# A change to a kernel

A Trainium2 kernel in raw Bass for eight cores. Each change is traced through the code before it is run; then its result is given, and at the end why.

## The inputs

From the reference program:

~~~python
kernel_name = 'mk_seq_preln_d2_jaxref_1024_8b3606'
~~~

The reference program's inputs, by name, type and shape, before any split over the cores:

~~~text
L0_attn_x: float32 [8, 2048, 1024]
L0_attn_Wq: float32 [1024, 1024]
L0_attn_bq: float32 [1024]
L0_attn_Wk: float32 [1024, 1024]
L0_attn_bk: float32 [1024]
L0_attn_Wv: float32 [1024, 1024]
L0_attn_bv: float32 [1024]
L0_attn_Wo: float32 [1024, 1024]
L0_attn_bo: float32 [1024]
L0_attn_decay_params: float32 [16, 2]
L0_attn_mix_weights: float32 [16, 2]
L0_ffn_weight: float32 [1024, 1024]
L0_ffn_bias: float32 [1024]
L1_attn_Wq: float32 [1024, 1024]
L1_attn_bq: float32 [1024]
L1_attn_Wk: float32 [1024, 1024]
L1_attn_bk: float32 [1024]
L1_attn_Wv: float32 [1024, 1024]
L1_attn_bv: float32 [1024]
L1_attn_Wo: float32 [1024, 1024]
L1_attn_bo: float32 [1024]
L1_attn_ln_gamma: float32 [1024]
L1_attn_ln_beta: float32 [1024]
L1_ffn_w_gate: float32 [2816, 1024]
L1_ffn_w_up: float32 [2816, 1024]
L1_ffn_w_down: float32 [1024, 2816]
~~~

## The kernel

This version passes the check below. Parts that the changes do not touch are left out, as marked.

~~~python
import numpy as np
import ml_dtypes
from contextlib import ExitStack
import concourse.bass as bass
import concourse.mybir as mybir
from concourse.bass_utils import run_bass_kernel_spmd
F32 = mybir.dt.float32
BF16 = mybir.dt.bfloat16
F16 = mybir.dt.float16
AF = mybir.ActivationFunctionType
ALU = mybir.AluOpType
AX = mybir.AxisListType
BFNP = ml_dtypes.bfloat16
T = 2048
D = 1024
NT = T // 128
NC = D // 128
NH = 16
NHP = 8
LNEPS = 1e-5
NI = 22
I_DIM = 2816
SB_LOW, SB_END = 16512, 229344
ND = 11
DN_AT = SB_END - (NI * D + 2 * NC * I_DIM) * 2
WG_AT = DN_AT + ND * D * 2
DN2_AT = WG_AT + NC * I_DIM * 2
WU_AT = DN2_AT + (NI - ND) * D * 2
class Space:
    def __init__(self, nc, prefix, at):
        self.nc, self.prefix, self.at = nc, prefix, at
    def __call__(self, name, shape, dtype):
        size = int(np.prod(shape[1:])) * mybir.dt.size(dtype)
        t = self.nc.alloc_sbuf_tensor_at(self.prefix + name, shape, dtype, offset=self.at)
        self.at += (size + 31) // 32 * 32
        assert self.at <= SB_END, (self.prefix + name, self.at)
        return t
class Tally:
    def __init__(self, nc, name):
        self.sem = nc.alloc_semaphore(name)
        self.n = 0
    def up(self):
        self.n += 1
        return 1
class Common:
    def __init__(self, nc):
        sp = Space(nc, "c_", SB_LOW)
# ... lines 48 to 66 stand in the diff
        self.w_loaded = nc.alloc_semaphore("ffn_weights_in")
        self.w_turned = nc.alloc_semaphore("ffn_weights_turned")
def layer_norm_stats(v, x, lst, c, bn, mean_var):
    for i in range(2):
        v.bn_stats(lst[:, c + 6 * i:c + 6 * i + 6], x[:, i * 512:(i + 1) * 512]).then_inc(bn.sem, bn.up())
# ... lines 72 to 76 left out
def block_scales(v, dv, xg, bm, nblk, qmax, eps):
    v.wait_ge(dv.sem, dv.n)
    v.tensor_reduce(bm[:, 0:nblk].unsqueeze(2), xg, AX.X, ALU.max,
                    apply_absolute_value=True).then_inc(dv.sem, dv.up())
# ... lines 81 to 88 left out
def quant_fp6(v, dv, x_ap, out_ap, scr, nblk, done, blk=32):
    W = nblk * blk
    bm, q = scr["bm"], scr["q8"]
# ... lines 92 to 102 left out
    v.tensor_tensor(qg, xg, rb, ALU.mult, saturate=False).then_inc(dv.sem, dv.up())
# ... lines 104 to 107 left out
class Prep:
    def __init__(self, nc, nm, at, jobs, slab, quant, blk):
        sb = Space(nc, nm, at)
        self.units = [(w, s, c, s0, ww) for w, s, nch, width, ww in jobs
                      for c in range(nch) for s0 in range(0, width, ww)]
# ... lines 113 to 115 left out
        self.scr["bm"] = sb("bm", [128, 3 * slab // blk], F32)
# ... lines 117 to 120 left out
        self.stored = [nc.alloc_semaphore(f"{nm}stored{i}") for i in range(2)]
    def load(self, sp, i):
        w, s, c, s0, ww = self.units[i]
        if i >= 2:
            sp.wait_ge(self.quantised, i - 1)
        sp.dma_start(out=self.wch[i % 2][:, 0:ww],
                     in_=w.ap()[c * 128:(c + 1) * 128, s0:s0 + ww]).then_inc(self.loaded[i % 2], 16)
    def sync_units(self, sp, a, b):
        if a == 0:
            self.load(sp, 0)
        for i in range(a, min(b, len(self.units))):
            if i + 1 < len(self.units):
                self.load(sp, i + 1)
            w, s, c, s0, ww = self.units[i]
            sp.wait_ge(self.quantised, i + 1)
            sp.dma_start(out=s.ap()[c * 128:(c + 1) * 128, s0:s0 + ww],
                         in_=self.wqb[i % 2][:, 0:ww]).then_inc(self.stored[i % 2], 16)
# ... lines 138 to 147 left out
    def sync_end(self, sp):
        n = len(self.units)
        sp.wait_ge(self.stored[0], 16 * ((n + 1) // 2))
        sp.wait_ge(self.stored[1], 16 * (n // 2))
class Prep4:
    def __init__(self, nc, nm, at, jobs):
        sb = Space(nc, nm, at)
        self.units = [(w, s, c, s0, ww) for w, s, nch, width, ww in jobs
                      for c in range(nch) for s0 in range(0, width, ww)]
# ... lines 157 to 159 left out
        self.bm = [sb(f"bm{i}", [128, 192], F32) for i in range(2)]
# ... lines 161 to 163 left out
        self.stored = [nc.alloc_semaphore(f"{nm}stored{i}") for i in range(4)]
        self.step = [nc.alloc_semaphore(f"{nm}lane_steps{i}") for i in range(2)]
        self.quantised = nc.alloc_semaphore(nm + "quantised")
    def load(self, sp, i):
        w, s, c, s0, ww = self.units[i]
        if i >= 4:
            sp.wait_ge(self.quantised, i - 3)
        sp.dma_start(out=self.wch[i % 4][:, 0:ww],
                     in_=w.ap()[c * 128:(c + 1) * 128, s0:s0 + ww]).then_inc(self.loaded[i % 4], 16)
    def sync_units(self, sp, turn, nturn, first):
        n = len(self.units)
        for i in range(3):
            self.load(sp, i)
        for i in range(n):
            if i + 3 < n:
                self.load(sp, i + 3)
            w, s, c, s0, ww = self.units[i]
            sp.wait_ge(self.quantised, i + 1)
            sp.dma_start(out=s.ap()[c * 128:(c + 1) * 128, s0:s0 + ww],
                         in_=self.wqb[i % 4][:, 0:ww]).then_inc(self.stored[i % 4], 16)
# ... lines 184 to 190 stand in the diff
            sp.wait_ge(self.stored[b], 16 * len(range(b, len(self.units), 4)))
    def lane(self, v, lane):
        for u in range(lane, len(self.units), 2):
            ww = self.units[u][4]
            nb, k, sem = ww // 16, 7 * (u // 2), self.step[lane]
            y, q, mag, bm, x = self.y[lane], self.q[lane], self.mag[lane], self.bm[lane], self.wch[u % 4]
# ... lines 197 to 201 left out
            v.tensor_reduce(bm[:, 0:nb].unsqueeze(2), xg, AX.X, ALU.max, apply_absolute_value=True).then_inc(sem, 1)
# ... lines 203 to 237 left out
def advance(steps, n):
    for _ in range(n):
        next(steps, None)
def build_fused():
    nc = bass.Bass("TRN2", target_bir_lowering=False)
    x0 = nc.dram_tensor("x", [T, D], F32, kind="ExternalInput")
    y = nc.dram_tensor("y", [T, D], F32, kind="ExternalOutput")
    x2 = nc.dram_tensor("xs2", [T, D], F32, kind="Internal")
    x3 = nc.dram_tensor("xs3", [T, D], F32, kind="Internal")
    def attn_dram(layer, pre):
# ... lines 248 to 254 stand in the diff
            d["gtab"] = nc.dram_tensor(pre + "gtab", [NH, NG], F16, kind="Internal")
        else:
# ... lines 257 to 259 left out
    dA = attn_dram(0, "a0_")
    f0_w = nc.dram_tensor("f0_w", [D, D], F32, kind="ExternalInput")
    f0_b = nc.dram_tensor("f0_b_row", [1, D], F32, kind="ExternalInput")
    f0_stg = nc.dram_tensor("f0_stg", [D, D], BF16, kind="Internal")
    dC = attn_dram(1, "a1_")
    f1_wg = nc.dram_tensor("f1_wg", [I_DIM, D], F32, kind="ExternalInput")
    f1_wu = nc.dram_tensor("f1_wu", [I_DIM, D], F32, kind="ExternalInput")
    f1_wd = nc.dram_tensor("f1_wd", [D, I_DIM], F32, kind="ExternalInput")
    stg_g = nc.dram_tensor("f1_stg_g", [I_DIM, D], BF16, kind="Internal")
    stg_u = nc.dram_tensor("f1_stg_u", [I_DIM, D], BF16, kind="Internal")
    stg_d = nc.dram_tensor("f1_stg_dn", [D, I_DIM], BF16, kind="Internal")
    cm = Common(nc)
    prep = Prep(nc, "p0_", cm.wo_at, [(f0_w, f0_stg, NC, D, D)], D, quant_fp6, 32)
    heads(nc, dv, "a0_", 0, cm, dA, x0, prep)
    rows0(nc, cm, dA, dC, x0, x2, f0_stg, f0_b)
    prep = Prep4(nc, "p1_", SB_END - 42 * 1024, [(f1_wd, stg_d, NC, I_DIM, 704), (f1_wg, stg_g, NI, D, D),
# ... lines 276 to 284 left out
def heads(nc, dv, pre, layer, cm, dram, x_d, prep):
    ctx = ExitStack()
    sb = Space(nc, pre, cm.rest)
    def ps(name, shape, dtype=F32):
        return ctx.enter_context(nc.psum_tensor(pre + name, shape, dtype))
    def sem(name):
        return nc.alloc_semaphore(pre + name)
# ... lines 292 to 313 stand in the diff
    psS = [ps("psS0", [128, 1024]), ps("psS1", [128, 1024])]
    pA, pB, pj = [ps("pA0", [128, 512]), ps("pA1", [128, 512])], ps("pB", [128, 512]), ps("pj", [128, 512])
    ptr = [pA[0].bitcast(BF16), pB.bitcast(BF16)]
    def pqk(i):
        return pA[1] if i < 8 and i % 2 else pj
    c_in = sem("consts_in")
# ... lines 320 to 328 stand in the diff
        vp, ve = sem("v_projected"), sem("v_copied")
        mk = sem("masked")
        dm_in, dist_in = sem("decays_in"), sem("dist_in")
        mix_v, mix_a = sem("mix_vector"), sem("mix_scalar")
# ... lines 333 to 344 stand in the diff
            if hp < 2 and layer == 1:
                continue
            if hp >= 2:
                g.wait_ge(qk, 8 * (hp - 1))
            for j, src in enumerate((dram["wqT"], dram["wkT"])):
# ... lines 350 to 359 stand in the diff
        for h2 in range(2):
            h = 2 * hp + h2
            sp.dma_start(out=emask[hp % 2][:, h2 * 4096:h2 * 4096 + 3968],
                         in_=bass.AP(dram["gtab"], h * NG, [[1, 128], [1, 3968]])).then_inc(em_in[hp % 2], 16)
    def sync_heads(sp):
        def load_x(t):
            if t >= 4:
                sp.wait_ge(u_s, t - 3)
            sp.dma_start(out=xt[t % 4], in_=x_d.ap()[t * 128:(t + 1) * 128, :]).then_inc(x_in[t % 4], 16)
        if layer == 0:
            load_x(0)
            sp.dma_start(out=eye[:], in_=cm.eye_d.ap()).then_inc(eye_in, 16)
# ... lines 372 to 381 stand in the diff
            sp.wait_ge(g_v, 4)
            sp.dma_start(out=dram["gtab"].ap(), in_=gtab).then_inc(tab_out, 16)
# ... lines 384 to 389 stand in the diff
                sp.dma_start(out=cm.wdT[1][:, n * D:(n + 1) * D], in_=prep.units[0][1].ap()[:, c * 128:(c + 1) * 128],
                             transpose=True).then_inc(cm.w_loaded, 16)
            prep.sync_units(sp, turn, NI - ND, 4 * NC)
            prep.sync_end(sp)
    def vector_heads(v):
# ... lines 395 to 407 left out
        def table(k):
            cw = min(1024, NG - 1024 * k)
            v.wait_ge(g_a, 2 * k + 2)
            v.tensor_tensor(gtab[:, 1024 * k:1024 * k + cw], gtmp[0][:, 0:cw], gtmp[1][:, 0:cw], ALU.add).then_inc(g_v, 1)
        def stats(t):
            v.wait_ge(x_in[t % 4], 16 * (t // 4 + 1))
            if t >= 2:
                v.wait_ge(u_s, t - 1)
            layer_norm_stats(v, xt[t % 4], lst, (t % 2) * 16, cm.bn, mv_s)
        def normalise(t):
            c0 = (t % 2) * 16
            v.wait_ge(rstd_s, t + 1)
            if t >= 2:
# ... lines 421 to 431 stand in the diff
            units = prep.vector_units(v, dv, 0, len(prep.units))
            stats(0)
            for t in range(NT):
# ... lines 435 to 458 stand in the diff
            if hp >= 2:
                v.wait_ge(sc, 64 * (hp - 1))
            v.tensor_scalar(qkb[j][hp % 2][:, ts * 512:(ts + 1) * 512], pqk(i)[:],
                            (bq, bk)[j][:, hp:hp + 1], None, ALU.add).then_inc(qe, 1)
        if layer == 0:
            for g in range(NSTEP):
                hp, qb, kc = g // 64, g // 16 % 4, g % 16
                if g % 64 == 0:
                    v.wait_ge(em_in[hp % 2], 32 * (hp // 2 + 1))
                c0 = (T - 1) + qb * 512 - kc * 128
                m3 = msk[g % NM][:].rearrange("p (h w) -> p h w", h=2)
                p3 = psS[g % 2][:].rearrange("p (h w) -> p h w", h=2)
                em = emask[hp % 2][:]
# ... lines 472 to 474 left out
                    v.wait_ge(ex, g - NM + 1)
                v.tensor_tensor(m3, p3, e3, ALU.mult).then_inc(mk, 1)
# ... lines 477 to 483 stand in the diff
            for h in range(64):
                advance(units, 2)
                if h % 2 == 0 and h >= 2:
                    weigh(h // 2 - 1)
                advance(units, 8)
                if h < 56:
                    qk_copy(8 + h)
            for _ in units:
                pass
        weigh(31)
    def scalar_heads(s):
# ... lines 495 to 501 left out
        def u_copy(t):
            s.wait_ge(tr, t + 1)
            s.activation(out=u_fm[:].rearrange("p (c w) -> p c w", c=NC)[:, :, t * 128:(t + 1) * 128],
                         in_=ptr[t % 2][:].rearrange("p (c w) -> p c w", c=NC), func=AF.Identity,
                         bias=np.float32(0.0)).then_inc(cp, 1)
        def qk_copy(i):
            hp, (j, ts) = i // 8, GROUPS[i % 8]
            s.wait_ge(qk, i + 1)
            if hp >= 2:
                s.wait_ge(sc, 64 * (hp - 1))
            s.activation(out=qkb[j][hp % 2][:, ts * 512:(ts + 1) * 512], in_=pqk(i)[:], func=AF.Identity,
                         bias=(bq, bk)[j][:, hp:hp + 1]).then_inc(qe, 1)
        def table(k):
            cw = min(1024, NG - 1024 * k)
            if k == 0:
                s.wait_ge(dist_in, 16)
            else:
                s.wait_ge(g_v, k)
# ... lines 520 to 532 stand in the diff
                    s.activation(out=dm[:, 2:4], in_=dm[:, 2:4], func=AF.Exp).then_inc(mix_a, 1)
                if t == 6:
                    s.wait_ge(mix_v, 6)
                    s.activation(out=dm[:, 2:4], in_=dm[:, 2:4], func=AF.Ln).then_inc(mix_a, 1)
# ... lines 537 to 543 stand in the diff
        def recip(b):
            s.wait_ge(pvd, 16 * (b + 1))
            s.activation(out=lsum[:], in_=pB[:], func=AF.Ln).then_inc(lnd, 1)
            s.wait_ge(lnd, b + 1)
            if b:
                s.wait_ge(at, b)
            s.activation(out=rec[:], in_=lsum[:], func=AF.Exp, scale=np.float32(-1.0)).then_inc(rc, 1)
        for g in range(NSTEP):
            if g >= NE:
                s.wait_ge(pvd, g - NE + 1)
            if layer == 0:
                s.wait_ge(mk, g + 1)
# ... lines 556 to 565 left out
    def tensor_heads(pe):
        def transposes(t):
            if t == 0:
                pe.wait_ge(eye_in, 16)
            pe.wait_ge(u_s, t + 1)
            if t >= 2:
                pe.wait_ge(cp, t - 1)
            for c in range(NC):
                inst = pe.transpose(ptr[t % 2][:, c * 128:(c + 1) * 128], ubf[t % 2][:, c * 128:(c + 1) * 128], eye[:])
            inst.then_inc(tr, 1)
        def v_project(t):
            if t == 0:
                pe.wait_ge(wv_in, 16)
            pe.wait_ge(cp, t + 1)
            if t >= 2:
                pe.wait_ge(ve, t - 1)
            for half in range(2):
                for c in range(NC):
                    inst = pe.matmul(psS[t % 2][:, half * 512:(half + 1) * 512],
                                     u_fm[:, c * T + t * 128:c * T + (t + 1) * 128],
                                     wv[:, c * D + half * 512:c * D + half * 512 + 512], start=(c == 0), stop=(c == NC - 1))
            inst.then_inc(vp, 1)
        def qk_project(i, c):
            hp, (j, ts) = i // 8, GROUPS[i % 8]
            if c == 0:
                if i % 8 == 0:
                    pe.wait_ge(w_in[hp % 2], 32 * (layer * NHP // 2 + hp // 2 + 1))
# ... lines 593 to 596 left out
            w0, u = j * D + c * 128, u_fm[:, c * T + ts * 512:c * T + (ts + 1) * 512]
            pe.matmul(pqk(i)[0:64, :], wqk[hp % 2][:, w0:w0 + 64], u, start=(c == 0), stop=(c == NC - 1),
                      tile_position=(0, 0))
            inst = pe.matmul(pqk(i)[64:128, :], wqk[hp % 2][:, w0 + 64:w0 + 128], u, start=(c == 0), stop=(c == NC - 1),
                             tile_position=(0, 64))
# ... lines 602 to 612 stand in the diff
            for c in range(NC):
                qk_project(i, c)
        scores_read = mk if layer == 0 else ex
        q_need = {0: 2, 4: 3, 8: 4, 12: 5, 16: 6, 32: 7, 48: 8}
        def scores(g):
            hp, qb, kc = g // 64, g // 16 % 4, g % 16
            qsl, ksl = slice(qb * 512, (qb + 1) * 512), slice(kc * 128, (kc + 1) * 128)
            q, k = qkb[0][hp % 2], qkb[1][hp % 2]
            if g % 64 in q_need:
                pe.wait_ge(qe, 8 * hp + q_need[g % 64])
# ... lines 623 to 627 left out
        def weighted(g):
            hp, b, kc = g // 64, g // 16, g % 16
            vb = kc * D + hp * 128
            e, first, last = ebf[g % NE], kc == 0, kc == NT - 1
# ... lines 632 to 657 left out
def rows0(nc, cm, dA, dC, x_d, y_d, stg, fb_d):
    ctx = ExitStack()
    sb = Space(nc, "r0_", cm.rest)
    def ps(name, shape, dtype=F32):
        return ctx.enter_context(nc.psum_tensor("r0_" + name, shape, dtype))
# ... lines 663 to 671 stand in the diff
    u32 = sb("u32", [128, D], F32)
    q8, bm = sb("q8", [128, D], FP8), sb("bm", [128, 3 * 32], F32)
    xqb, xqT = [sb(f"xqb{i}", [128, D], BF16) for i in range(2)], [sb(f"xqT{i}", [128, D], BF16) for i in range(2)]
    ub = [sb(f"ub{i}", [128, D], BF16) for i in range(3)]
# ... lines 676 to 683 stand in the diff
    fm, fa, mvb, rsb, ubs = sem("ffn"), sem("ffn_added"), sem("mean_var1"), sem("rstd1"), sem("u1")
    tu, cu, vm, vc = sem("u1_transposed"), sem("u1_copied"), sem("v_projected"), sem("v_copied")
    small = Tally(nc, "r0_scalar_steps")
    def sync_r0(sp):
        def load(t):
# ... lines 689 to 700 stand in the diff
                sp.wait_ge(ubs, t)
            sp.dma_start(out=y_d.ap()[t * 128:(t + 1) * 128, :], in_=xt[t % 4][:]).then_inc(st[t % 4], 16)
            if t + 3 < NT:
                load(t + 3)
# ... lines 705 to 713 stand in the diff
            for j, src in enumerate((dC["wqT"], dC["wkT"])):
# ... lines 715 to 720 stand in the diff
            q3 = q8[:].rearrange("p (n i) -> p n i", i=32)
            v.wait_ge(ua, t + 1)
            if t:
# ... lines 724 to 730 stand in the diff
            v.tensor_tensor(q3, u3, bm[:, 64:96].unsqueeze(2).broadcast_to([128, 32, 32]), ALU.mult,
                            saturate=False).then_inc(q.sem, q.up())
            v.wait_ge(q.sem, q.n)
            if t >= 2:
# ... lines 735 to 760 stand in the diff
    def scalar_r0(s):
        def rstd(lst, c, out):
            s.activation(out=lst[:, c:c + 1], in_=lst[:, c + 13:c + 14], func=AF.Ln, bias=cm.epsb[:, 0:1]).then_inc(small.sem, small.up())
            s.wait_ge(small.sem, small.n)
            s.activation(out=lst[:, c + 14:c + 15], in_=lst[:, c:c + 1], func=AF.Exp, scale=np.float32(-0.5)).then_inc(small.sem, small.up())
# ... lines 766 to 772 stand in the diff
                rstd(lsta, c, rsa)
                s.wait_ge(rsa, t + 1)
                if t:
# ... lines 776 to 782 stand in the diff
                             in_=pu[:].rearrange("p (c w) -> p c w", c=NC), func=AF.Copy).then_inc(cu, 1)
            if t < NT:
# ... lines 785 to 787 left out
                s.activation(out=xqT[t % 2][:], in_=pxq[:], func=AF.Copy).then_inc(cq, 1)
            if 1 <= t <= NT:
# ... lines 790 to 795 left out
                s.activation(out=ub[k % 3][:], in_=xt[k % 4][:], func=AF.Identity, scale=lstb[:, c + 14:c + 15],
                             bias=lstb[:, c + 15:c + 16]).then_inc(ubs, 1)
    def tensor_r0(pe):
        def out_project(t, fs):
# ... lines 800 to 812 stand in the diff
        out_project(0, 1)
        for t in range(NT + 2):
            if t + 1 < NT:
                out_project(t + 1, 0)
            if 2 <= t:
# ... lines 818 to 821 left out
                for c in range(NC):
                    inst = pe.transpose(pu[:, c * 128:(c + 1) * 128], ub[k % 3][:, c * 128:(c + 1) * 128], eye[:])
                inst.then_inc(tu, 1)
            if t < NT:
# ... lines 826 to 828 left out
                for c in range(NC):
                    inst = pe.transpose(pxq[:, c * 128:(c + 1) * 128], xqb[t % 2][:, c * 128:(c + 1) * 128], eye[:])
# ... lines 831 to 833 left out
            if 2 <= t:
                k = t - 2
                pe.wait_ge(cu, k + 1)
                if k == 0:
                    pe.wait_ge(wv_in, 16)
                else:
                    pe.wait_ge(vc, k)
                for fs in range(2):
                    for c in range(NC):
                        inst = pe.matmul(pv[:, fs * 512:(fs + 1) * 512], u_fm[:, c * T + k * 128:c * T + (k + 1) * 128],
                                         wv[:, c * D + fs * 512:c * D + (fs + 1) * 512], start=(c == 0), stop=(c == NC - 1))
                inst.then_inc(vm, 1)
# ... lines 846 to 860 stand in the diff
        block.gpsimd(gpsimd_r0)
        block.vector(vector_r0)
# ... lines 863 to 865 left out
def rows1(nc, cm, dram, x_d, y_d, stgs):
    ctx = ExitStack()
    sb = Space(nc, "r1_", SB_LOW + 8192 + NHP * T * 2 + NC * D * 2)
    def ps(name, shape, dtype=F32):
        return ctx.enter_context(nc.psum_tensor("r1_" + name, shape, dtype))
    def sem(name):
        return nc.alloc_semaphore("r1_" + name)
    NX, NS, NPT = 4, 4, 4
    attn, ones, wo, lst, eye = cm.attn, cm.ones, cm.wo[1], cm.lst, cm.eye
    gb = sb("gb", [128, 2 * D], F32)
    xt = [sb(f"xt{i}", [128, D], F32) for i in range(NX)]
    wrow = [sb(f"wrow{i}", [128, D], BF16) for i in range(NS)]
    yv = [sb(f"y{i}", [128, D], F32) for i in range(2)]
    lst2 = Space(nc, "r1_", SB_LOW + 7168)("lst2", [128, 2 * 16], F32)
    assert sb.at <= WG_AT
    wgT, wuT = (Space(nc, "f1_", at)(name, [128, NC * I_DIM], BF16) for at, name in ((WG_AT, "wgT"), (WU_AT, "wuT")))
# ... lines 882 to 888 stand in the diff
    def share(t):
        return range(min(3 * t, len(gates)), min(3 * t + 3, len(gates)))
# ... lines 891 to 897 stand in the diff
            if n >= NS:
                sp.wait_ge(turned, n - NS + 1)
            sp.dma_start(out=wrow[n % NS][:], in_=stg.ap()[r * 128:(r + 1) * 128, :]).then_inc(row_in[n % NS], 16)
        load(0)
        sp.dma_start(out=gb[:], in_=dram["gb"].ap().broadcast_to([128, 2 * D])).then_inc(gb_in, 16)
        for n in share(0):
            rows(n)
        for t in range(1, NX - 1):
            load(t)
        for t in range(NT):
            if t + NX - 1 < NT:
                load(t + NX - 1)
            for n in share(t + 1):
                rows(n)
# ... lines 912 to 918 stand in the diff
            g.wait_ge(us, t + 1)
            g.tensor_tensor(xt[t % NX][:], xt[t % NX][:], gb[:, D:2 * D], ALU.add).then_inc(xb, 1)
    def vector_r1(v):
        def finish(t):
# ... lines 923 to 926 left out
            v.scalar_tensor_tensor(out=xt[t % NX][:], in0=yv[t % 2][:], scalar=lst2[:, c + 14:c + 15], in1=xt[t % NX][:],
                                   op0=ALU.mult, op1=ALU.add).then_inc(xo, 1)
        v.wait_ge(gb_in, 16)
        for t in range(NT):
# ... lines 931 to 933 left out
            v.tensor_add(yv[t % 2][:], po[t % 2][:], yv[t % 2][:]).then_inc(ya, 1)
            v.wait_ge(ya, t + 1)
            if t >= 2:
                v.wait_ge(xo, t - 1)
# ... lines 938 to 941 left out
            v.scalar_tensor_tensor(out=yv[t % 2][:], in0=yv[t % 2][:], scalar=lst2[:, c + 12:c + 13], in1=gb[:, 0:D],
                                   op0=ALU.subtract, op1=ALU.mult).then_inc(zs, 1)
        finish(NT - 1)
# ... lines 945 to 951 stand in the diff
                         bias=lst[:, c + 15:c + 16]).then_inc(us, 1)
        def weight_copy(n):
            w, stg, r = gates[n]
            s.wait_ge(turned, n + 1)
            s.activation(out=w[:].rearrange("p (c i) -> p c i", c=NC)[:, :, r * 128:(r + 1) * 128],
                         in_=ptr[n % NPT][:].rearrange("p (c i) -> p c i", c=NC), func=AF.Copy).then_inc(cm.w_turned, 1)
        u(0)
        for t in range(NT):
            c = (t % 2) * 16
            s.wait_ge(mv, t + 1)
            s.activation(out=lst2[:, c + 15:c + 16], in_=lst2[:, c + 13:c + 14], func=AF.Ln, bias=cm.epsb[:, 0:1]).then_inc(ln, 1)
            s.wait_ge(ln, t + 1)
            s.activation(out=lst2[:, c + 14:c + 15], in_=lst2[:, c + 15:c + 16], func=AF.Exp, scale=np.float32(-0.5)).then_inc(rs, 1)
# ... lines 965 to 968 left out
    def tensor_r1(pe):
        def transposes(n):
            pe.wait_ge(row_in[n % NS], 16 * (n // NS + 1))
            if n >= NPT:
                pe.wait_ge(cm.w_turned, n - NPT + 1)
            for c in range(NC):
# ... lines 975 to 980 stand in the diff
                    transposes(n)
            if t >= 2:
                pe.wait_ge(ya, t - 1)
            for fs in range(2):
                fsl = slice(fs * 512, (fs + 1) * 512)
# ... lines 986 to 992 stand in the diff
                transposes(n)
    with nc.Block() as block:
# ... lines 995 to 1019 left out
def ffn1(nc, cm, x_d, y_d, stg_d, weights):
    ctx = ExitStack()
    sb = Space(nc, "f1_", SB_LOW + 8192)
    def ps(name, shape, dtype=F32):
        return ctx.enter_context(nc.psum_tensor("f1_" + name, shape, dtype))
    def sem(name):
        return nc.alloc_semaphore("f1_" + name)
    NQ = 8
# ... lines 1028 to 1030 left out
    xt = [sb(f"xt{i}", [128, D], F32) for i in range(3)]
# ... lines 1032 to 1036 left out
    bm = [sb(f"bm{i}", [128, 96], F32) for i in range(4)]
    qb = [sb(f"qb{i}", [128, 512], BF16) for i in range(NQ)]
    xqT = [sb(f"xqT{i}", [128, D], BF16) for i in range(2)]
# ... lines 1040 to 1044 left out
    x_in, st = [sem(f"x_in{i}") for i in range(3)], [sem(f"stored{i}") for i in range(3)]
# ... lines 1046 to 1052 left out
    pieces, at, group = ffn1_order()
    def width(p):
        return 512 if p[0] == "x" else ISL[p[2]][1] - ISL[p[2]][0]
    def load(sp, t):
        if t >= 3:
            sp.wait_ge(st[t % 3], 16 * (t // 3))
        sp.dma_start(out=xt[t % 3][:], in_=x_d.ap()[t * 128:(t + 1) * 128, :]).then_inc(x_in[t % 3], 16)
# ... lines 1060 to 1266 left out
    def tensor_f1(pe):
        def transposes(p):
            e, n = group[p], at[p]
            pe.wait_ge(qs, n + 1)
            if e >= 2:
                pe.wait_ge(ev, e - 1)
            for c in range(width(p) // 128):
                inst = pe.transpose(ptr[e % 2][:, c * 128:(c + 1) * 128], qb[n % NQ][:, c * 128:(c + 1) * 128], eye[:])
            inst.then_inc(tr, 1)
        def gate_up(m):
# ... lines 1277 to 1288 left out
            for c in range(NC):
                inst = pe.matmul(pu[m % 2][:, 0:i1 - i0], xqT[t % 2][:, c * 128:(c + 1) * 128],
                                 wuT[:, c * I_DIM + i0:c * I_DIM + i1], start=(c == 0), stop=(c == NC - 1))
            inst.then_inc(um, 1)
        def down(m):
# ... lines 1294 to 1300 left out
            for ic in range(i0 // 128, i1 // 128):
                wd, w0 = (cm.wdT[0], ic * D) if ic < ND else (cm.wdT[1], (ic - ND) * D)
                for fs in range(2):
                    inst = pe.matmul(pd[:, fs * 512:(fs + 1) * 512], hqT[m % 3][:, ic * 128 - i0:ic * 128 - i0 + 128],
# ... lines 1305 to 1328 left out
def _attn_host_inputs(Wq, bq, Wk, bk, Wv, bv, Wo, bo):
    d = {}
    d["wqT"] = np.ascontiguousarray(Wq.T)
    d["wkT"] = np.ascontiguousarray(Wk.T)
    d["wvT"] = np.ascontiguousarray(Wv.T)
# ... lines 1334 to 1340 stand in the diff
def _get_prog(name, builder):
    if name not in _progs:
# ... lines 1343 to 1379 left out
~~~

## The check

Each version is built for the chip and then run in the instruction-level simulator with its race detector on. The run must end, and the outputs must be finite and agree with the reference within bounds. A version can fail by a data race, a semaphore race, a deadlock, NaN or inf, wrong values, a read of memory that it has not written, or a refusal by the build. The simulator fills memory that was never written with NaN and refuses most reads of bytes that still belong to an earlier tile.

## Change 1, to the kernel above

~~~diff
--- before.py
+++ after.py
@@ -48,19 +48,24 @@
         self.eye, self.ones = sp("eye", [128, 128], BF16), sp("ones", [128, 128], BF16)
         self.epsb = sp("epsb", [128, 1], F32)
         self.lst = sp("lst", [128, NT * 16], F32)
-        self.bo = [sp(f"bo{i}", [1, D], BF16) for i in range(2)]
+        self.bo = sp("bo", [1, D], BF16)
         sp.at = SB_LOW + 8192
         self.attn = sp("attn", [128, NHP * T], BF16)
         self.u_fm = sp("u_fm", [128, NC * T], BF16)
         self.v_all = sp("v_all", [128, NT * D], BF16)
         self.wqk = [sp(f"wqk{i}", [128, 2 * D], BF16) for i in range(2)]
         self.rest = sp.at
+        self.wf = Space(nc, "c_", self.rest)("wf", [128, NC * D], BF16)
+        self.wf_in = nc.alloc_semaphore("first_ffn_weight_in")
+        self.bo_in = nc.alloc_semaphore("bo_row_in")
         self.wo_at = SB_END - NC * D * 2
         self.wo = [Space(nc, "c_", self.wo_at)("wo0", [128, NC * D], BF16), self.u_fm[:, 0:NC * D]]
         self.dist = nc.inline_tensor(np.abs(np.arange(NG, dtype=np.float32) - (T - 1)).reshape(1, NG), name="dist")
         self.eye_d = nc.inline_tensor(np.eye(128, dtype=BFNP), name="eye_bf")
         self.qk_in = [nc.alloc_semaphore(f"qk_weights_in{i}") for i in range(2)]
         self.bn = Tally(nc, "half_statistics")
+        self.x_in = [nc.alloc_semaphore(f"x_in{i}") for i in range(4)]
+        self.x_st = [nc.alloc_semaphore(f"x_stored{i}") for i in range(4)]
         self.wdT = [Space(nc, "c_", DN_AT)("wd0", [128, ND * D], BF16),
                     Space(nc, "c_", DN2_AT)("wd1", [128, (NI - ND) * D], BF16)]
         self.wo_in = [nc.alloc_semaphore(f"wo_in{i}") for i in range(2)]
@@ -184,7 +189,7 @@
             if first + 4 <= i < first + 4 + nturn:
                 if i == first + 4:
                     for b in range(4):
-                        sp.wait_ge(self.stored[b], 16 * len(range(b, first, 4)))
+                        sp.wait_ge(self.stored[b], 16 * len(range(b, i + 1, 4)))
                 turn(sp, i - first - 4)
     def sync_end(self, sp):
         for b in range(4):
@@ -248,7 +253,7 @@
         d = {}
         for nm, shape in (("wqT", [D, D]), ("wkT", [D, D]), ("wvT", [D, D]),
                           ("woT", [D, D]), ("bq_pc", [128, NC]), ("bk_pc", [128, NC]),
-                          ("bv_row", [1, D]), ("bo_row", [1, D])):
+                          ("bv_pc", [128, NC]), ("bo_row", [1, D])):
             d[nm] = nc.dram_tensor(pre + nm, shape, F32, kind="ExternalInput")
         if layer == 0:
             d["dpmix"] = nc.dram_tensor(pre + "dpmix", [NH, 4], F32, kind="ExternalInput")
@@ -292,22 +297,22 @@
     LAG = 3 if layer == 0 else 2
     NE, NM = LAG + 2, 3
     attn, u_fm, v_all, wqk, eye, ones, epsb = cm.attn, cm.u_fm, cm.v_all, cm.wqk, cm.eye, cm.ones, cm.epsb
-    bq, bk = sb("bq", [128, NC], F32), sb("bk", [128, NC], F32)
+    if layer == 0:
+        emask = [sb(f"emask{i}", [128, 2 * 4096], F16) for i in range(2)]
+    bq, bk, bv = [sb(n, [128, NC], F32) for n in ("bq", "bk", "bv")]
     qkb = [[sb(f"{n}b{i}", [128, T], BF16) for i in range(2)] for n in "qk"]
     ebf = [sb(f"ebf{i}", [128, 1024], BF16) for i in range(NE)]
     if layer == 1:
         assert sb.at + 2 * 512 * 4 <= DN2_AT
-    lsum, rec = sb("lsum", [128, 512], F32), sb("rec", [128, 512], F32)
+    lsum, rec, mean = [sb(n, [128, 512], F32) for n in ("lsum", "rec", "mean")]
     if layer == 0:
         lst = sb("lst", [128, 2 * 16], F32)
         msk = [sb(f"msk{i}", [128, 1024], F32) for i in range(NM)]
-        emask = [sb(f"emask{i}", [128, 2 * 4096], F16) for i in range(2)]
         dm = sb("dm", [16, 8], F32)
         dist, gtmp = emask[1].bitcast(F32)[0:16, 0:NG], [msk[n][0:16, :] for n in range(2)]
         gtab = emask[0][0:16, 0:NG]
         a32 = attn.bitcast(F32)
         xt = [a32[:, i * D:(i + 1) * D] for i in range(2)] + [qkb[j][1].bitcast(F32)[:, 0:D] for j in range(2)]
-        bvb = a32[:, 2 * D:3 * D]
         ubf = [attn[:, 6 * D + i * D:7 * D + i * D] for i in range(2)]
         wv = attn[:, 8 * D:16 * D]
         assert sb.at <= cm.wo_at
@@ -320,9 +325,9 @@
     w_in = cm.qk_in
     qk, qe = sem("qk_projected"), sem("qk_copied")
     sc, ex, pvd = sem("scores"), sem("exps"), sem("pv_done")
-    lnd, rc, at = sem("sums_log"), sem("recip"), sem("attn_written")
+    lnd, rc, at, biased = sem("sums_log"), sem("recip"), sem("attn_weighted"), sem("attn_biased")
     if layer == 0:
-        bv_in, wv_in, c_one, eye_in = sem("bv_in"), sem("wv_in"), sem("ones_set"), sem("eye_in")
+        wv_in, c_one, eye_in = sem("wv_in"), sem("ones_set"), sem("eye_in")
         x_in = [sem(f"x_in{i}") for i in range(4)]
         mv_s, ln_s, rstd_s, u_s = sem("mean_var"), sem("ln_var"), sem("rstd"), sem("u_written")
         tr, cp = sem("transposed"), sem("u_fm_copied")
@@ -333,12 +338,23 @@
         g_a, g_v, tab_out = sem("decay_exp"), sem("decay_summed"), sem("decays_out")
         em_in = [sem(f"emask_in{i}") for i in range(2)]
     def gpsimd_heads(g):
+        def bias(b):
+            if b == 0:
+                g.wait_ge(c_in, 48)
+            g.wait_ge(at, b + 1)
+            g.tensor_scalar(attn[:, (b // 4) * T + (b % 4) * 512:(b // 4) * T + (b % 4 + 1) * 512], mean[:],
+                            bv[:, b // 4:b // 4 + 1], None, ALU.add).then_inc(biased, 1)
         if layer == 0:
             g.dma_start(out=wv.rearrange("p (c f) -> p c f", c=NC),
                         in_=dram["wvT"].ap().rearrange("(c p) f -> p c f", p=128)).then_inc(wv_in, 16)
         for hp in range(NHP):
+            if hp == 0 and layer == 0:
+                g.wait_ge(u_s, 2)
+            if hp == 1 and layer == 0:
+                prep.sync_units(g, 0, len(prep.units))
+            for b in range(max(4 * hp - 12, 0), max(4 * hp - 8, 0)):
+                bias(b)
             if hp == 2 and layer == 0:
-                prep.sync_units(g, 0, len(prep.units))
                 prep.sync_end(g)
                 g.dma_start(out=cm.wo[0][:].rearrange("p (c f) -> p c f", c=NC),
                             in_=dram["woT"].ap().rearrange("(c p) f -> p c f", p=128)).then_inc(cm.wo_in[0], 16)
@@ -350,10 +366,14 @@
                 g.dma_start(out=wqk[hp % 2][:, j * D:(j + 1) * D].rearrange("p (c f) -> p c f", c=NC),
                             in_=src.ap().rearrange("(c p) f -> p c f", p=128)
                             [:, :, hp * 128:(hp + 1) * 128]).then_inc(w_in[hp % 2], 16)
+        for b in range(20, 27):
+            bias(b)
         if layer == 1:
             g.wait_ge(qk, 8 * NHP)
             g.dma_start(out=cm.wo[1].rearrange("p (c f) -> p c f", c=NC),
                         in_=dram["woT"].ap().rearrange("(c p) f -> p c f", p=128)).then_inc(cm.wo_in[1], 16)
+        for b in range(27, 32):
+            bias(b)
     def load_emask(sp, hp):
         if hp >= 2:
             sp.wait_ge(mk, 64 * (hp - 1))
@@ -372,10 +392,10 @@
             for t in range(1, 4):
                 load_x(t)
             sp.dma_start(out=dm[:, 0:4], in_=dram["dpmix"].ap()).then_inc(dm_in, 16)
-            sp.dma_start(out=bvb, in_=dram["bv_row"].ap().broadcast_to([128, D])).then_inc(bv_in, 16)
             sp.dma_start(out=dist, in_=cm.dist.ap().broadcast_to([16, NG])).then_inc(dist_in, 16)
         sp.dma_start(out=bq[:], in_=dram["bq_pc"].ap()).then_inc(c_in, 16)
         sp.dma_start(out=bk[:], in_=dram["bk_pc"].ap()).then_inc(c_in, 16)
+        sp.dma_start(out=bv[:], in_=dram["bv_pc"].ap()).then_inc(c_in, 16)
         if layer == 0:
             for t in range(4, NT):
                 load_x(t)
@@ -384,6 +404,11 @@
             sp.wait_ge(tab_out, 16)
             for hp in range(NHP):
                 load_emask(sp, hp)
+            prep.sync_end(sp)
+            sp.wait_ge(mk, 64 * (NHP - 1))
+            for c in range(NC):
+                sp.dma_start(out=cm.wf[:, c * D:(c + 1) * D], in_=prep.units[0][1].ap()[:, c * 128:(c + 1) * 128],
+                             transpose=True).then_inc(cm.wf_in, 16)
         else:
             def turn(sp, n):
                 c = ND + n
@@ -421,11 +446,6 @@
                 v.wait_ge(tr, t - 1)
             v.tensor_scalar(ubf[t % 2], xt[t % 4], lst[:, c0 + 12:c0 + 13], lst[:, c0 + 14:c0 + 15],
                             ALU.subtract, ALU.mult).then_inc(u_s, 1)
-        def v_copy(t):
-            if t == 0:
-                v.wait_ge(bv_in, 16)
-            v.wait_ge(vp, t + 1)
-            v.tensor_tensor(v_all[:, t * D:(t + 1) * D], psS[t % 2][:], bvb, ALU.add).then_inc(ve, 1)
         if layer == 0:
             v.memset(epsb[:], LNEPS).then_inc(c_one, 1)
             v.memset(ones[:], 1.0).then_inc(c_one, 1)
@@ -435,24 +455,21 @@
                 if t + 1 < NT:
                     stats(t + 1)
                 normalise(t)
-                if t >= 2:
-                    v_copy(t - 2)
                 if t == 4:
                     decays()
                 if t == 5:
                     mix()
-                if 7 <= t < 11:
-                    table(t - 7)
-                if t >= 3:
-                    advance(units, 6)
-            v_copy(NT - 2)
-            v_copy(NT - 1)
+                if 8 <= t < 12:
+                    table(t - 8)
+                if t >= 4:
+                    advance(units, 4)
             for _ in units:
                 pass
         def weigh(b):
             v.wait_ge(rc, b + 1)
-            v.tensor_mul(attn[:, (b // 4) * T + (b % 4) * 512:(b // 4) * T + (b % 4 + 1) * 512],
-                         pA[b % 2][:], rec[:]).then_inc(at, 1)
+            if b:
+                v.wait_ge(biased, b)
+            v.tensor_mul(mean[:], pA[b % 2][:], rec[:]).then_inc(at, 1)
         def qk_copy(i):
             hp, (j, ts) = i // 8, GROUPS[i % 8]
             v.wait_ge(qk, i + 1)
@@ -477,7 +494,7 @@
                 if kc == 4 and g >= 16:
                     weigh(g // 16 - 1)
         else:
-            v.wait_ge(c_in, 32)
+            v.wait_ge(c_in, 48)
             for i in range(8):
                 qk_copy(i)
             units = prep.vector_units(v)
@@ -520,13 +537,20 @@
             for n in range(2):
                 s.activation(out=gtmp[n][:, 0:cw], in_=dist[:, 1024 * k:1024 * k + cw], func=AF.Exp, scale=dm[:, n:n + 1],
                              bias=dm[:, 2 + n:3 + n]).then_inc(g_a, 1)
+        def v_copy(t):
+            s.wait_ge(vp, t + 1)
+            s.activation(out=v_all[:, t * D:(t + 1) * D], in_=psS[t % 2][:], func=AF.Identity,
+                         bias=np.float32(0.0)).then_inc(ve, 1)
         if layer == 0:
             s.wait_ge(c_one, 1)
             rstd(0)
-            for t in range(NT):
+            for t in range(NT + 4):
                 if t + 1 < NT:
                     rstd(t + 1)
-                u_copy(t)
+                if t < NT:
+                    u_copy(t)
+                if t >= 4:
+                    v_copy(t - 4)
                 if t == 4:
                     s.wait_ge(mix_v, 3)
                     s.activation(out=dm[:, 0:2], in_=dm[:, 0:2], func=AF.Ln).then_inc(mix_a, 1)
@@ -537,7 +561,7 @@
                     s.wait_ge(mix_a, 3)
                 if 7 <= t < 11:
                     table(t - 7)
-        s.wait_ge(c_in, 32)
+        s.wait_ge(c_in, 48)
         if layer == 0:
             for i in range(8):
                 qk_copy(i)
@@ -602,11 +626,11 @@
             if c == NC - 1:
                 inst.then_inc(qk, 1)
         if layer == 0:
-            transposes(0)
-            for t in range(NT):
-                if t + 1 < NT:
-                    transposes(t + 1)
-                v_project(t)
+            for t in range(NT + 3):
+                if t < NT:
+                    transposes(t)
+                if t >= 3:
+                    v_project(t - 3)
             pe.wait_ge(ve, NT)
             pe.wait_ge(c_one, 2)
         for i in range(8):
@@ -663,9 +687,9 @@
     def sem(name):
         return nc.alloc_semaphore("r0_" + name)
     attn, u_fm, v_all, eye, ones, wo = cm.attn, cm.u_fm, cm.v_all, cm.eye, cm.ones, cm.wo[0]
-    wf, wv = sb("wf", [128, NC * D], BF16), sb("wv", [128, NC * D], BF16)
-    bvb = sb("bvb", [128, D], F32)
-    fbr = sb("fbr", [1, D], BF16)
+    sb.at += 2 * NC * D
+    wf, wv = cm.wf, sb("wv", [128, NC * D], BF16)
+    bob, fbb, qeps = sb("bob", [128, D], F32), sb("fbb", [128, D], F32), sb("qeps", [128, 32], F32)
     lsta = sb("lsta", [128, 2 * 16], F32)
     lstb = cm.lst
     xt = [sb(f"xt{i}", [128, D], F32) for i in range(4)]
@@ -676,8 +700,9 @@
     assert sb.at <= cm.wo_at
     po, pf, pv = ps("po", [128, 1024]), ps("pf", [128, 1024]), ps("pv", [128, 1024])
     pxq, pu = ps("pxq", [128, 1024], BF16), ps("pu", [128, 1024], BF16)
-    wf_in, wv_in, row_in, bv_in = sem("wf_in"), sem("wv_in"), sem("rows_in"), sem("bv_in")
-    x_in, st = [sem(f"x_in{i}") for i in range(4)], [sem(f"stored{i}") for i in range(4)]
+    wv_in, bo_in, fb_in, qe_set = sem("wv_in"), sem("bo_in"), sem("fb_in"), sem("quant_floor_set")
+    xo, xf = sem("x_out_bias"), sem("x_ffn_bias")
+    x_in, st = cm.x_in, cm.x_st
     om, oa, mva, rsa, ua = sem("projected"), sem("added"), sem("mean_var"), sem("rstd"), sem("u")
     q, tq, cq = Tally(nc, "r0_quant"), sem("xq_transposed"), sem("xq_copied")
     xq = sem("quantised")
@@ -689,12 +714,11 @@
             if t >= 4:
                 sp.wait_ge(st[t % 4], 16 * (t // 4))
             sp.dma_start(out=xt[t % 4][:], in_=x_d.ap()[t * 128:(t + 1) * 128, :]).then_inc(x_in[t % 4], 16)
-        for t in range(3):
-            load(t)
-        for c in range(NC):
-            sp.dma_start(out=wf[:, c * D:(c + 1) * D], in_=stg.ap()[:, c * 128:(c + 1) * 128],
-                         transpose=True).then_inc(wf_in, 16)
-        sp.dma_start(out=bvb[:], in_=dC["bv_row"].ap().broadcast_to([128, D])).then_inc(bv_in, 16)
+        load(0)
+        sp.dma_start(out=bob[:], in_=dA["bo_row"].ap().broadcast_to([128, D])).then_inc(bo_in, 16)
+        load(1)
+        sp.dma_start(out=fbb[:], in_=fb_d.ap().broadcast_to([128, D])).then_inc(fb_in, 16)
+        load(2)
         for t in range(NT):
             sp.wait_ge(fa, t + 1)
             if t >= 1:
@@ -705,9 +729,12 @@
         for i in range(4):
             sp.wait_ge(st[i], 16 * (NT // 4))
     def gpsimd_r0(g):
-        g.dma_start(out=cm.bo[0][:], in_=dA["bo_row"].ap()).then_inc(row_in, 16)
-        g.dma_start(out=fbr[:], in_=fb_d.ap()).then_inc(row_in, 16)
-        g.dma_start(out=cm.bo[1][:], in_=dC["bo_row"].ap()).then_inc(row_in, 16)
+        def out_bias(t):
+            g.wait_ge(x_in[t % 4], 16 * (t // 4 + 1))
+            g.tensor_tensor(xt[t % 4][:], xt[t % 4][:], bob[:], ALU.add).then_inc(xo, 1)
+        def ffn_bias(t):
+            g.wait_ge(ua, t + 1)
+            g.tensor_tensor(xt[t % 4][:], xt[t % 4][:], fbb[:], ALU.add).then_inc(xf, 1)
         g.dma_start(out=wv[:].rearrange("p (c f) -> p c f", c=NC),
                     in_=dC["wvT"].ap().rearrange("(c p) f -> p c f", p=128)).then_inc(wv_in, 16)
         for hp in range(2):
@@ -715,6 +742,15 @@
                 g.dma_start(out=cm.wqk[hp][:, j * D:(j + 1) * D].rearrange("p (c f) -> p c f", c=NC),
                             in_=src.ap().rearrange("(c p) f -> p c f", p=128)
                             [:, :, hp * 128:(hp + 1) * 128]).then_inc(cm.qk_in[hp], 16)
+        g.dma_start(out=cm.bo[:], in_=dC["bo_row"].ap()).then_inc(cm.bo_in, 16)
+        g.wait_ge(bo_in, 16)
+        out_bias(0)
+        out_bias(1)
+        g.wait_ge(fb_in, 16)
+        for t in range(NT):
+            ffn_bias(t)
+            if t + 2 < NT:
+                out_bias(t + 2)
     def vector_r0(v):
         def quant(t):
             u3 = u32[:].rearrange("p (n i) -> p n i", i=32)
@@ -724,7 +760,8 @@
                 v.wait_ge(xq, t)
             v.tensor_reduce(bm[:, 0:32].unsqueeze(2), u3, AX.X, ALU.max, apply_absolute_value=True).then_inc(q.sem, q.up())
             v.wait_ge(q.sem, q.n)
-            v.tensor_scalar(bm[:, 32:64], bm[:, 0:32], 2.0 ** 6 / 7.5, 2.0 ** 6 * 1e-30, ALU.mult, ALU.max).then_inc(q.sem, q.up())
+            v.scalar_tensor_tensor(out=bm[:, 32:64], in0=bm[:, 0:32], scalar=2.0 ** 6 / 7.5, in1=qeps[:],
+                                   op0=ALU.mult, op1=ALU.max).then_inc(q.sem, q.up())
             v.wait_ge(q.sem, q.n)
             v.reciprocal(bm[:, 64:96], bm[:, 32:64]).then_inc(q.sem, q.up())
             v.wait_ge(q.sem, q.n)
@@ -735,26 +772,23 @@
                 v.wait_ge(tq, t - 1)
             v.tensor_tensor(xqb[t % 2][:].rearrange("p (n i) -> p n i", i=32), q3,
                             bm[:, 32:64].unsqueeze(2).broadcast_to([128, 32, 32]), ALU.mult).then_inc(xq, 1)
-        for t in range(NT + 3):
+        v.memset(qeps[:], 2.0 ** 6 * 1e-30).then_inc(qe_set, 1)
+        v.wait_ge(qe_set, 1)
+        for t in range(NT + 1):
             if t < NT:
-                v.wait_ge(x_in[t % 4], 16 * (t // 4 + 1))
+                v.wait_ge(xo, t + 1)
                 v.wait_ge(om, t + 1)
                 v.tensor_add(xt[t % 4][:], po[:], xt[t % 4][:]).then_inc(oa, 1)
                 v.wait_ge(oa, t + 1)
                 if t >= 2:
                     v.wait_ge(ua, t - 1)
                 layer_norm_stats(v, xt[t % 4], lsta, (t % 2) * 16, cm.bn, mva)
-            if 3 <= t:
-                v.wait_ge(vm, t - 2)
-                if t == 3:
-                    v.wait_ge(bv_in, 16)
-                v.tensor_tensor(v_all[:, (t - 3) * D:(t - 2) * D], pv[:], bvb[:], ALU.add).then_inc(vc, 1)
             if t < NT:
                 quant(t)
             if 1 <= t <= NT:
                 k = t - 1
                 v.wait_ge(fm, k + 1)
-                v.wait_ge(ua, k + 1)
+                v.wait_ge(xf, k + 1)
                 v.tensor_add(xt[k % 4][:], pf[:], xt[k % 4][:]).then_inc(fa, 1)
                 v.wait_ge(fa, k + 1)
                 layer_norm_stats(v, xt[k % 4], lstb, k * 16, cm.bn, mvb)
@@ -766,7 +800,7 @@
             s.activation(out=lst[:, c + 1:c + 2], in_=lst[:, c + 12:c + 13], func=AF.Copy, scale=np.float32(-1.0)).then_inc(small.sem, small.up())
             s.wait_ge(small.sem, small.n)
             s.activation(out=lst[:, c + 15:c + 16], in_=lst[:, c + 1:c + 2], func=AF.Copy, scale=lst[:, c + 14:c + 15]).then_inc(out, 1)
-        for t in range(NT + 2):
+        for t in range(NT + 3):
             if t < NT:
                 c = (t % 2) * 16
                 s.wait_ge(mva, t + 1)
@@ -776,7 +810,11 @@
                     s.wait_ge(xq, t)
                 s.activation(out=u32[:], in_=xt[t % 4][:], func=AF.Identity, scale=lsta[:, c + 14:c + 15],
                              bias=lsta[:, c + 15:c + 16]).then_inc(ua, 1)
-            if 2 <= t:
+            if 3 <= t:
+                k = t - 3
+                s.wait_ge(vm, k + 1)
+                s.activation(out=v_all[:, k * D:(k + 1) * D], in_=pv[:], func=AF.Copy).then_inc(vc, 1)
+            if 2 <= t < NT + 2:
                 k = t - 2
                 s.wait_ge(tu, k + 1)
                 s.activation(out=u_fm[:].rearrange("p (c w) -> p c w", c=NC)[:, :, k * 128:(k + 1) * 128],
@@ -800,13 +838,11 @@
             fsl = slice(fs * 512, (fs + 1) * 512)
             if t == 0 and fs == 0:
                 pe.wait_ge(cm.wo_in[0], 16)
-                pe.wait_ge(row_in, 48)
             if t and fs == 0:
                 pe.wait_ge(oa, t)
             for g in range(NHP):
-                pe.matmul(po[:, fsl], attn[:, g * T + t * 128:g * T + (t + 1) * 128],
-                          wo[:, g * D + fs * 512:g * D + (fs + 1) * 512], start=(g == 0), stop=False)
-            inst = pe.matmul(po[:, fsl], ones[0:1, :], cm.bo[0][0:1, fsl], start=False, stop=True)
+                inst = pe.matmul(po[:, fsl], attn[:, g * T + t * 128:g * T + (t + 1) * 128],
+                                 wo[:, g * D + fs * 512:g * D + (fs + 1) * 512], start=(g == 0), stop=(g == NHP - 1))
             if fs:
                 inst.then_inc(om, 1)
         out_project(0, 0)
@@ -846,15 +882,14 @@
             if t < NT:
                 pe.wait_ge(cq, t + 1)
                 if t == 0:
-                    pe.wait_ge(wf_in, 16 * NC)
+                    pe.wait_ge(cm.wf_in, 16 * NC)
                 else:
                     pe.wait_ge(fa, t)
                 for fs in range(2):
                     fsl = slice(fs * 512, (fs + 1) * 512)
                     for c in range(NC):
-                        pe.matmul(pf[:, fsl], xqT[t % 2][:, c * 128:(c + 1) * 128],
-                                  wf[:, c * D + fs * 512:c * D + (fs + 1) * 512], start=(c == 0), stop=False)
-                    inst = pe.matmul(pf[:, fsl], ones[0:1, :], fbr[0:1, fsl], start=False, stop=True)
+                        inst = pe.matmul(pf[:, fsl], xqT[t % 2][:, c * 128:(c + 1) * 128],
+                                         wf[:, c * D + fs * 512:c * D + (fs + 1) * 512], start=(c == 0), stop=(c == NC - 1))
                 inst.then_inc(fm, 1)
     with nc.Block() as block:
         block.sync(sync_r0)
@@ -882,7 +917,7 @@
     po = [ps(f"po{i}", [128, 1024]) for i in range(2)]
     ptr = [ps(f"ptr{i}", [128, 1024], BF16) for i in range(NPT)]
     gb_in, row_in, turned = sem("gamma_beta_in"), [sem(f"weight_rows_in{i}") for i in range(NS)], sem("weights_transposed")
-    x_in, st = [sem(f"x_in{i}") for i in range(NX)], [sem(f"stored{i}") for i in range(NX)]
+    x_in, st, past = cm.x_in, cm.x_st, NT // 4
     om, us, ya, mv, ln, rs, zs, xb, xo = (sem("projected"), sem("u"), sem("y"), sem("mean_var"),
                                           sem("ln_var"), sem("rstd"), sem("z"), sem("x_beta"), sem("x_next"))
     gates = [(w, stg, r) for r in range(NI) for w, stg in ((wgT, stgs[0]), (wuT, stgs[1]))]
@@ -891,7 +926,7 @@
     def sync_r1(sp):
         def load(t):
             if t >= NX:
-                sp.wait_ge(st[t % NX], 16 * (t // NX))
+                sp.wait_ge(st[t % NX], 16 * (past + t // NX))
             sp.dma_start(out=xt[t % NX][:], in_=x_d.ap()[t * 128:(t + 1) * 128, :]).then_inc(x_in[t % NX], 16)
         def rows(n):
             w, stg, r = gates[n]
@@ -912,7 +947,7 @@
             sp.wait_ge(xo, t + 1)
             sp.dma_start(out=y_d.ap()[t * 128:(t + 1) * 128, :], in_=xt[t % NX][:]).then_inc(st[t % NX], 16)
         for i in range(NX):
-            sp.wait_ge(st[i], 16 * len(range(i, NT, NX)))
+            sp.wait_ge(st[i], 16 * (past + NT // NX))
     def gpsimd_r1(g):
         g.wait_ge(gb_in, 16)
         for t in range(NT):
@@ -945,7 +980,7 @@
     def scalar_r1(s):
         def u(t):
             c = t * 16
-            s.wait_ge(x_in[t % NX], 16 * (t // NX + 1))
+            s.wait_ge(x_in[t % NX], 16 * (past + t // NX + 1))
             if t >= 2:
                 s.wait_ge(xo, t - 1)
             s.activation(out=yv[t % 2][:], in_=xt[t % NX][:], func=AF.Identity, scale=lst[:, c + 14:c + 15],
@@ -975,6 +1010,7 @@
                 inst = pe.transpose(ptr[n % NPT][:, c * 128:(c + 1) * 128], wrow[n % NS][:, c * 128:(c + 1) * 128], eye[:])
             inst.then_inc(turned, 1)
         pe.wait_ge(cm.wo_in[1], 16)
+        pe.wait_ge(cm.bo_in, 16)
         for t in range(NT):
             if t >= 2:
                 for n in share(t - 2):
@@ -986,7 +1022,7 @@
                 for g in range(NHP):
                     pe.matmul(po[t % 2][:, fsl], attn[:, g * T + t * 128:g * T + (t + 1) * 128],
                               wo[:, g * D + fs * 512:g * D + (fs + 1) * 512], start=(g == 0), stop=False)
-                inst = pe.matmul(po[t % 2][:, fsl], ones[0:1, :], cm.bo[1][0:1, fsl], start=False, stop=True)
+                inst = pe.matmul(po[t % 2][:, fsl], ones[0:1, :], cm.bo[0:1, fsl], start=False, stop=True)
             inst.then_inc(om, 1)
         for t in range(NT - 2, NT):
             for n in share(t):
@@ -1334,7 +1370,7 @@
     d["woT"] = np.ascontiguousarray(Wo.T)
     d["bq_pc"] = np.ascontiguousarray(bq.reshape(NC, 128).T)
     d["bk_pc"] = np.ascontiguousarray(bk.reshape(NC, 128).T)
-    d["bv_row"] = np.ascontiguousarray(bv.reshape(1, D))
+    d["bv_pc"] = np.ascontiguousarray(bv.reshape(NC, 128).T)
     d["bo_row"] = np.ascontiguousarray(bo.reshape(1, D))
     return d
 _progs = {}
~~~

### Trace

1. Hunks in order.
- `Common`: `bo` becomes one row; `wf` is placed at `self.rest`; new `wf_in`, `bo_in`, `x_in`, `x_st`.
- `Prep4.sync_units`: store waits cover `range(b, i + 1, 4)`.
- `attn_dram` and host: `bv_row` becomes `bv_pc`.
- `heads` allocation: `emask` moves to the front; `bv` (32 bytes) and `mean` (2048 bytes) are new; `bvb` goes.
- `gpsimd_heads`: `bias(b)` reads `mean`, writes `attn`, increments `biased`; `prep.sync_units` moves to hp 1.
- `sync_heads`: third `c_in` DMA; transposes into `cm.wf` at the end of layer 0.
- Vector/scalar/tensor heads: `v_copy` moves to ScalarE; `weigh` writes `mean`; the transpose lead becomes 3.
- `rows0`: biases move to GpSimd adds, the `v_copy` to ScalarE; `qeps` is new; rank-one bias matmuls are removed.
- `rows1`: shared `x_in`/`x_st` with offset `past`; wait on `cm.bo_in`.

2. `Prep4` store waits. At i = 36 (first = 32) the store of unit 36 has been issued just above. `range(b, 37, 4)` has 10 entries for b = 0 and 9 for the others, matching issued stores 0 to 36. No wait asks for a store not yet issued. All 32 `f1_wd` stores (8 chunks of 4 pieces) are covered.

3. Does `wf` collide with live `emask`? `emask[0]` is 8192 F16 = 16384 bytes at `cm.rest`, and `wf` is 8192 BF16 = 16384 bytes at the same place. The transposes follow `sp.wait_ge(mk, 64 * (NHP - 1))`, that is 448. Steps 0 to 447 include hp 6, the last user of `emask[0]`; hp 7 uses `emask[1]`. The hp 6 load finished before VectorE read it. The source is ordered by `prep.sync_end(sp)`. Closed by the `mk` wait.

4. Layer 0 space. `rest` = 16512 + 8192 + 3·32768 + 8192 = 131200. Then `emask` 32768 → 163968; three 32-byte biases → 164064; `qkb` 16384 → 180448; five `ebf` 10240 → 190688; `lsum`, `rec`, `mean` 6144 → 196832; `lst` 128 → 196960; `msk` 12288 → 209248; `dm` 32 → 209280. `cm.wo_at` = 212960. It fits.

5. Layer 1 space. `DN_AT` = 229344 − (22528 + 45056)·2 = 94176. `WG_AT` = 94176 + 22528 = 116704. `DN2_AT` = 116704 + 45056 = 161760.
The allocator: 131200 + 96 = 131296; `qkb` 16384 → 147680; NE = LAG + 2 = 4, `ebf` 8192 → 155872. The guard `assert sb.at + 2 * 512 * 4 <= DN2_AT` gives 159968 ≤ 161760 and holds. But three buffers now follow: `lsum` 155872–157920, `rec` 157920–159968, `mean` 159968–162016. Does `mean` run past `DN2_AT`? Yes, by 256 bytes: `mean[:, 448:512]` occupies 161760–162016, the same bytes as `cm.wdT[1][:, 0:128]`. `Space.__call__` asserts only `SB_END`, so the build does not stop here. Before the change the two buffers ended at 159936.

6. Are both owners of those 256 bytes live together? In layer 1 `turn(sp, 0)` issues `sp.dma_start(out=cm.wdT[1][:, n * D:(n + 1) * D], ..., transpose=True)` with n = 0, covering columns 0 to 1023. It runs at i = 36 of `Prep4.sync_units`, inside the layer 1 heads block. Before it come `quantised` ≥ 37 and the stores.
VectorE writes `mean` in `weigh(b)`: `v.wait_ge(rc, b + 1)`, `v.wait_ge(biased, b)`, then `v.tensor_mul(mean[:], ...)`, for b = 0 to 31. In its loop over h, `weigh(h // 2 - 1)` runs at even h, ten `advance` steps per h, and `weigh(31)` comes after the loop. The quantisation of 76 units is spread over that loop, so unit 36 falls within it, and later `weigh` calls rewrite `mean` after `quantised` reaches 37.

7. Does a wait order them? The SP wait on `quantised` can order only earlier VectorE writes before the DMA. Later `weigh` calls wait on `rc` and `biased`; those come from ScalarE and GpSimd, whose printed chains (`pvd`, `lnd`, `at`) contain no `cm.w_loaded`. GpSimd's `bias(b)` reads all of `mean[:]` after `at` only. So the transpose write is unordered with a `bias` read. Besides the race, the last `weigh(31)` leaves attention values in the first 128 columns of the down weight, so values would be wrong as well.

8. Layer 0 heads, reached earlier. `v_project(t - 3)` needs `cp` ≥ t − 2 and `ve` ≥ t − 4. ScalarE does `u_copy(t)` then `v_copy(t - 4)`, and PE runs `transposes(t)` before `v_project(t - 3)`; transpose t needs `cp` ≥ t − 1. At t = 4: `transposes(4)` needs `cp` 3, while ScalarE's `v_copy(0)` needs `vp` 1, issued by PE at t = 3. No cycle. At the tail, ScalarE reaches t = 19 and copies 15; PE reaches t = 18 and projects 15.

9. `bias` distribution. hp 3 takes b 0 to 3, hp 7 takes 16 to 19, then 20 to 26 and 27 to 31: all 32. The hp 3 weights wait on `at` ≥ 4, reached early in hp 1, whose weights were loaded already. No deadlock. `mean` and `bv` are SBUF, so GpSimd may read them; the Trainium skill bars GpSimd only from PSUM. Each GpSimd add is per partition, so the core-to-core hazard does not arise between them. `mean` reuse is closed by `biased` ≥ b.

10. Dropping the bias row from V is sound because normalised weights sum to one, and `bv` chunk b // 4 holds the head pair's 128 features.

11. `rows0`: `xt` gets `bob` after `x_in`, then `po`; `ffn_bias(t)` waits `ua`, and `pf` is added after `xf`. The gpsimd list runs `ffn_bias(t)` then `out_bias(t + 2)`, which waits on a load issued by t − 1 of the sync loop. Tile 3's load follows store 0, needing `xf` 1, already done. ScalarE's `v_copy` at t = 3 waits `vm` 1, issued by PE at its t = 2. No cycle.

12. `rows1`: each slot of `x_in` and `x_st` stands at 16·4 = 64 after `rows0`; `past` = 4 makes the first wait 80. The counts agree. `cm.bo` is waited on by PE.

13. Forecast: everything else traced closes. The fault is `mean` in layer 1 overlapping `wdT[1]` by 256 bytes, with a DMA write and a GpSimd read that nothing orders. The race detector should meet this before the output comparison; wrong values are the second possibility.

Verdict before the run: it fails with a data race (chance of passing: 4 in 100).

### Result

The version failed with a data race.

~~~text
RaceCondition: Single-core race (core 0)
WRITE(c_wd1_56) without proper synchronization with prior op READ(a1_mean_12274) which is Pool instruction #131, but this WRITE is only synchronized with Pool instructions through #130. The current op is SDMA packets on HWDGE queue of SP (qSPDynamicHW) engines 0,1,2,3,4,5,6,7,8,9,10,11,12,13,14,15 (#161 on engine 0).
Prior Instruction I-12644 :  PL TensorScalarPtr out=[dt.bfloat16@c_attn_48_set+7168:[[16384, 128], [1, 512]]] in=[dt.float32@a1_mean_12274_set:[[512, 128], [1, 512]], dt.float32@a1_bv_12263_set+3:[[8, 128], [1, 1]]] op0=AluOpType.add reverse0=False op1=AluOpType.bypass reverse1=False apply_transpose=False is_tensor_scalar_addr=False is_scalar_tensor_tensor=False is_tensor_tensor_scan=False negate_second_output=False  update:S[a1_attn_biased]++1
Current Instruction I-12435 :  SP DmaTransposeAnt out=[dt.bfloat16@c_wd1_56_set:[[11264, 128], [1, 1024]]] in=[dt.bfloat16@f1_stg_dn_set+1408:[[2816, 1024], [1, 128]]] tile_src_rows=16 tile_src_cols=128  update:S[ffn_weights_in]+=16
~~~

## Why change 1 failed

Another version passed the same check. Against the failing version:

~~~diff
--- before.py
+++ after.py
@@ -21,7 +21,7 @@
 NI = 22
 I_DIM = 2816
 SB_LOW, SB_END = 16512, 229344
-ND = 11
+ND = 12
 DN_AT = SB_END - (NI * D + 2 * NC * I_DIM) * 2
 WG_AT = DN_AT + ND * D * 2
 DN2_AT = WG_AT + NC * I_DIM * 2
~~~

In layer 1, `mean` and `cm.wdT[1]` share bytes. The guard `assert sb.at + 2 * 512 * 4 <= DN2_AT` still counts two 2048-byte buffers: 155872 + 4096 = 159968 ≤ 161760. The next line now allocates three (`lsum`, `rec`, `mean`), so `mean` occupies 159968 to 162016. `wd1` begins at `DN2_AT` = 161760, so `mean[:, 448:512]` lies on its first 256 bytes. `Space` asserts only `SB_END`.

The message shows the pair. Output offset 7168 = 3·2048 + 2·512 is `bias(14)`, reading `mean`. Source offset 1408 = 11·128 is `turn(sp, 0)`, transposing into `wd1`. SP's waits on `quantised` and `stored` imply Pool progress only through #130, while that read is #131. The deciding rule, from the message, is that an overlapping write must be ordered after the earlier read.

`ND = 12` moves `DN2_AT` to 163808, above 162016. The overlap is gone: a cure. `WU_AT` stays 184288, as `wd1` shrinks to ten chunks. The kernel before the change was protected because `lsum` and `rec` ended at 159936.

By the code a chip would be harmed too: the `weigh` calls still to come rewrite bytes holding down-weights, or the DMA overwrites `mean` before `bias` reads it (not run).

The trace in hindsight. Step 5 decided it, with the sum 162016 against 161760; steps 6 and 7 showed that both owners are live and unordered. The message names the Pool read and SP transpose of that overlap. Two slips, neither of which changes the verdict: step 7 says `bias(b)` reads `mean[:]` "after `at` only"; for b = 0 the code also has `g.wait_ge(c_in, 48)`, which does not order the transpose. Step 7 also says that the wait on `quantised` "can order only earlier VectorE writes"; it also orders earlier Pool reads, since `weigh` has `v.wait_ge(biased, b)` ahead of the later units, and the message counts Pool instructions through #130 as ordered. Step 6 rested partly on left-out lines: the "76 units" need the cut-off `Prep4` job list, and the pace of `vector_units` is unprinted. The result settles that `turn(sp, 0)` is unordered with `bias(14)`. The second fault in step 7, overwritten down-weights, comes from the same overlap and is absent from the passing version.

To carry over. When a buffer is added after a hand-written space guard whose constant counts the buffers to come, recount that constant and compare the last buffer's end with the next fixed-address tensor live in the same phase.
